# Quantised convolutions, spatial attention and two Mamba state-space stages

A Trainium2 kernel in Tile, and a series of changes to it. Each change is traced through the code, then its result is given.

The kernel runs a quantised convolution block with batch normalisation, then per-image attention and a Mamba scan, then a token Mamba stage. In `attention_and_mamba` a static loop over steps injects, decays, scans and sums state chunks, with one scan per step from step 0 on. The generators `ends`, `preparations` and `attentions` are advanced once per step from step 0 on, after `sums`. TensorE accumulates the scan output in the PSUM tile `yps[b]`; VectorE scans, GpSimd takes part of the products, and ScalarE does the activations. Tile pools with a fixed number of slots per tag hold the tiles, and `Tables` orders the activation-table loads against the `Exp`, `Ln` and `Silu` activations.

## The inputs

The reference program's inputs, by name, type and shape:

~~~text
x: float32 [64, 128, 28, 28]
L0_conv_w1: float32 [128, 128, 3, 3]
L0_conv_w2: float32 [128, 128, 3, 3]
L0_conv_mask2: float32 [128, 128, 3, 3]
L0_conv_gamma1: float32 [128]
L0_conv_beta1: float32 [128]
L0_conv_gamma2: float32 [128]
L0_conv_beta2: float32 [128]
L1_conv_Wq: float32 [16, 128]
L1_conv_bq: float32 [16]
L1_conv_Wk: float32 [16, 128]
L1_conv_bk: float32 [16]
L1_conv_Wv: float32 [128, 128]
L1_conv_bv: float32 [128]
L1_conv_gamma: float32 [1]
L2_conv_norm_w: float32 [128]
L2_conv_norm_b: float32 [128]
L2_conv_W_in: float32 [320, 128]
L2_conv_conv_w: float32 [160, 4]
L2_conv_conv_b: float32 [160]
L2_conv_W_x: float32 [56, 160]
L2_conv_W_dt: float32 [160, 8]
L2_conv_b_dt: float32 [160]
L2_conv_A_log: float32 [160, 24]
L2_conv_D: float32 [160]
L2_conv_W_out: float32 [128, 160]
L2_conv_fusion_w: float32 [128, 128]
L2_conv_scale: float32 [1]
L3_conv_in_proj_w: float32 [64, 16]
L3_conv_conv_w: float32 [32, 4]
L3_conv_conv_b: float32 [32]
L3_conv_x_proj_w: float32 [33, 32]
L3_conv_dt_proj_w: float32 [32, 1]
L3_conv_dt_proj_b: float32 [32]
L3_conv_A_log: float32 [32, 16]
L3_conv_D: float32 [32]
L3_conv_out_proj_w: float32 [16, 32]
L3_conv_gn_gamma: float32 [128]
L3_conv_gn_beta: float32 [128]
~~~

## The kernel

This version passes the check below. Parts that the changes do not touch are left out, as marked.

~~~python
from contextlib import ExitStack
import concourse.bass as bass
import concourse.tile as tile
from concourse import bass_isa, mybir
from concourse.masks import make_identity
from concourse._compat import with_exitstack
F32 = mybir.dt.float32
BF16 = mybir.dt.bfloat16
AF = mybir.ActivationFunctionType
ALU = mybir.AluOpType
AX = mybir.AxisListType
PSUM = bass.MemoryType.PSUM
DRAM = bass.MemoryType.DRAM
C = 128
HW = 28
T = HW * HW
HT = T // 2
MAGIC = 12582912.0
BN_EPS = 1e-5
VEC = dict(
    gamma1=1, beta1=1, gamma2=1, beta2=1,
    att_gamma=1, bq=1, bk=1,
# ... lines 23 to 31 left out
def columns(widths):
    at, out = 0, {}
    for name, w in widths.items():
        out[name] = (at, at + w)
        at += w
    return out, at
VEC_AT, NVEC = columns(VEC)
PK3_AT, NPK3 = columns(PK3)
PK4_AT, NPK4 = columns(PK4)
TOK_AT = columns(PK4 | PK4_TOK)[0]
def halves(ap):
    return ap.rearrange("p (h x) -> p h x", h=2)
@with_exitstack
def tile_kernel(ctx: ExitStack, tc: tile.TileContext, x, w1t, w2t, m2t, vecs, pk3, pk4, out):
    nc = tc.nc
    NB = x.shape[0]
    cpool = ctx.enter_context(tc.tile_pool(name="cpool", bufs=1))
    dram = ctx.enter_context(tc.tile_pool(name="dram", bufs=1, space=DRAM))
    vec = cpool.tile([C, NVEC], F32, name="vec")
    nc.sync.dma_start(vec, vecs)
    def v(name, i=0, p=C):
        a = VEC_AT[name][0] + i
        return vec[:p, a : a + 1]
    ident = cpool.tile([C, C], F32, name="ident")
    make_identity(nc, ident)
    eps = cpool.tile([C, 1], F32, name="eps")
    nc.vector.memset(eps, BN_EPS)
    x2d = [dram.tile([C, T], F32, name=f"x2d{b}") for b in range(NB)]
    utd = [dram.tile([C, 2, T], F32, name=f"utd{b}") for b in range(NB)]
    ztd = [dram.tile([C, 2, T], F32, name=f"ztd{b}") for b in range(NB)]
# ... lines 62 to 66 left out
def bn_affine(nc, pool, stats, gamma, beta, unit, eps, name):
    mv = pool.tile([C, 2], F32, name=f"mv{name}")
    nc.vector.bn_aggr(mv, stats.rearrange("p n s -> p (n s)"))
    std = pool.tile([C, 1], F32, name=f"std{name}")
    nc.scalar.activation(std, mv[:, 1:2], AF.Sqrt, bias=eps, scale=unit * unit)
    rstd = pool.tile([C, 1], F32, name=f"rstd{name}")
    nc.vector.reciprocal(rstd, std)
    s = pool.tile([C, 1], F32, name=f"s{name}")
    nc.vector.tensor_scalar(s, rstd, gamma, unit, ALU.mult, ALU.mult)
    ms = pool.tile([C, 1], F32, name=f"ms{name}")
    nc.vector.tensor_mul(ms, mv[:, 0:1], s)
    b15 = pool.tile([C, 1], F32, name=f"b15{name}")
# ... lines 79 to 97 left out
def conv_block(tc, cpool, dram, x, w1t, w2t, m2t, v, eps):
    nc = tc.nc
    NB = x.shape[0]
    GRP = 2
    c1d = [dram.tile([C, GRP, T], F32, name=f"c1d{b}") for b in range(NB // GRP)]
    c2d = [dram.tile([C, T], F32, name=f"c2d{b}") for b in range(NB)]
    with ExitStack() as ctx:
        wp = ctx.enter_context(tc.tile_pool(name="wq", bufs=1))
        big = ctx.enter_context(tc.tile_pool(name="cv", bufs=3))
        ps = ctx.enter_context(tc.tile_pool(name="cvps", bufs=4, space=PSUM))
        def quantised(name, src, mask, dtype):
            w = wp.tile([C, 9 * C], F32, name="w", tag="wtmp", bufs=2)
            nc.sync.dma_start(w, src)
            if mask is not None:
                m = wp.tile([C, 9 * C], F32, name="m", tag="wtmp2")
                nc.sync.dma_start(m, mask)
                nc.vector.scalar_tensor_tensor(w, m, 0.5, w, ALU.is_gt, ALU.mult)
            t = wp.tile([C, 9 * C], F32, name="t", tag="wtmp3", bufs=2)
            nc.scalar.activation(t, w, AF.Tanh)
            mx = wp.tile([C, 1], F32, name=f"mx{name}")
            nc.vector.tensor_reduce(mx, t, AX.X, ALU.max, apply_absolute_value=True)
            mxa = wp.tile([C, 1], F32, name=f"mxa{name}")
            nc.gpsimd.partition_all_reduce(mxa, mx, C, bass_isa.ReduceOp.max)
            r = wp.tile([C, 1], F32, name=f"r{name}")
# ... lines 122 to 126 left out
            q = wp.tile([C, 9, C], dtype, name=f"q{name}")
# ... lines 128 to 131 left out
        st1 = wp.tile([C, NB * 2, 6], F32, name="st1")
        for g in range(NB // GRP):
            xt = big.tile([C, GRP, T], F32, name="xt")
            nc.sync.dma_start(xt, x[g * GRP : (g + 1) * GRP].rearrange("b c t -> c b t"))
            raw = big.tile([C, GRP, T], F32, name="raw")
            for k in range(GRP):
                acc = ps.tile([C, 2, 512], F32, name="acc")
                conv3x3(nc, acc, q1, xt[:, k, :])
                nc.scalar.copy(halves(raw[:, k, :]), acc[:, :, :HT])
                for h in range(2):
                    nc.vector.bn_stats(st1[:, (g * GRP + k) * 2 + h, :], raw[:, k, h * HT : (h + 1) * HT])
            nc.sync.dma_start(c1d[g], raw)
        s1, b1x15 = bn_affine(nc, wp, st1, v("gamma1"), v("beta1"), 1.0 / 15.0, eps, "1")
        s1x15 = wp.tile([C, 1], F32, name="s1x15")
        nc.vector.tensor_scalar(s1x15, s1, 15.0, None, ALU.mult)
        st2 = wp.tile([C, NB * 2, 6], F32, name="st2")
        for g in range(NB // GRP):
            ld = big.tile([C, GRP, T], F32, name="xt")
            nc.sync.dma_start(ld, c1d[g])
            act = big.tile([C, GRP, T], F32, name="act")
            nc.scalar.activation(act, ld, AF.Relu, bias=b1x15, scale=s1x15)
            nc.vector.tensor_scalar(act, act, 15.0, MAGIC, ALU.min, ALU.add)
            qa = big.tile([C, GRP, T], BF16, name="qa")
            nc.vector.tensor_scalar(qa, act, MAGIC, None, ALU.subtract)
            for k in range(GRP):
                acc = ps.tile([C, 2, 512], F32, name="acc")
                conv3x3(nc, acc, q2, qa[:, k, :])
                raw = big.tile([C, T], F32, name="raw2")
                nc.scalar.copy(halves(raw), acc[:, :, :HT])
                for h in range(2):
                    nc.vector.bn_stats(st2[:, (g * GRP + k) * 2 + h, :], raw[:, h * HT : (h + 1) * HT])
                nc.sync.dma_start(c2d[g * GRP + k], raw)
        s2, b2x15 = bn_affine(nc, cpool, st2, v("gamma2"), v("beta2"), 1.0 / 225.0, eps, "2")
    return c2d, s2, b2x15
class Tables:
    def __init__(self, tc):
        self.tc, self.load, self.since = tc, None, []
    def behind(self, ins, others):
        for o in others:
            self.tc.add_manual_dep(
                ins.ins, o.ins.name,
                mybir.DependencyInfo(mybir.DependencyClass.NoSync, mybir.DependencyReason.DATA), reason="table",
            )
    def act(self, *args, **kw):
        ins = self.tc.nc.scalar.activation(*args, **kw)
        if args[2] in (AF.Exp, AF.Ln, AF.Silu):
            if self.load is not None:
                self.behind(ins, [self.load])
            self.since.append(ins)
        return ins
    def use(self, name, after=()):
        ins = self.tc.nc.scalar.preload_act_table_set(name)
        self.behind(ins, (self.since or ([] if self.load is None else [self.load])) + list(after))
        self.load, self.since = ins, []
def all_of(steps):
    while True:
        try:
            next(steps)
        except StopIteration as end:
            return end.value
EXP_LN = "natural_log_exp_and_others"
SILU = "silu_and_others"
def attention_and_mamba(tc, tables, x, c2d, s2, b2x15, x2d, utd, ztd, pk3, pk4, vec, v, ident, eps):
    nc = tc.nc
    act = tables.act
    NB = x.shape[0]
    NT, TP = 7, 112
    NQ, NG = 5, 6
    QT, ET = T // 4, T // 8
    HW2 = HT + ET
    dram = tc.tile_pool(name="dram3", bufs=2, space=DRAM)
    with ExitStack() as ctx:
        dram = ctx.enter_context(dram)
        x1d = [dram.tile([C, T], F32, name=f"x1d{i}", bufs=1) for i in range(4)]
        wp = ctx.enter_context(tc.tile_pool(name="w3", bufs=1))
        pk = wp.tile([C, NPK3], F32, name="pk")
        nc.sync.dma_start(pk, pk3[:, :NPK3])
        def w(name, a=0, b=None, p=C):
            lo, hi = PK3_AT[name]
            return pk[:p, lo + a : (hi if b is None else lo + b)]
        mean_w = wp.tile([C, C], F32, name="mean_w")
        nc.vector.memset(mean_w, 1.0 / C)
        wxc = wp.tile([C, 256], F32, name="wxc")
        wz = wp.tile([C, 256], F32, name="wz")
        nc.sync.dma_start(wz, pk4[:, TOK_AT["Wz"][0] : TOK_AT["Wz"][1]])
        taps = wp.tile([C, 4, 160], F32, name="taps")
        winz = wp.tile([C, 160], F32, name="winz")
        bias = wp.tile([C, 2, 5], F32, name="bias")
        fixA = wp.tile([3, C], F32, name="fixA")
        fixB = wp.tile([3, 32], F32, name="fixB")
        with tc.tile_pool(name="w3t", bufs=1) as tp, tc.tile_pool(name="w3p", bufs=1, space=PSUM) as pp:
            tmp2 = tp.tile([C, 256], F32, name="tmp2")
# ... lines 224 to 226 left out
            once = tp.tile([C, 960], F32, name="once")
            nc.sync.dma_start(once, pk3[:, NPK3:])
            cwr = once[:, :640].rearrange("p (k d) -> p k d", k=4)
            win = once[:, 640:]
            nc.vector.tensor_scalar(winz, win[:, 160:], v("norm_w"), None, ALU.mult)
            winx = tp.tile([C, 160], F32, name="winx")
            nc.vector.tensor_scalar(winx, win[:, :160], v("norm_w"), None, ALU.mult)
            nc.vector.tensor_tensor(taps, cwr, winx.unsqueeze(1).broadcast_to([C, 4, 160]), ALU.mult)
            inb_ps = pp.tile([C, 512], F32, name="inb_ps")
            inb = tp.tile([C, 4], F32, name="inb")
# ... lines 237 to 248 left out
            sums = tp.tile([C, 2, 4], F32, name="sums")
# ... lines 250 to 260 left out
            for i, (fix, n) in enumerate(((fixA, C), (fixB, 32))):
                rows_ps = pp.tile([C, 512], F32, name=f"rows_ps{i}")
# ... lines 263 to 266 left out
        p2 = ctx.enter_context(tc.tile_pool(name="p3", bufs=2))
        p1 = ctx.enter_context(tc.tile_pool(name="p3b", bufs=1))
        st = ctx.enter_context(tc.tile_pool(name="st3", bufs=3))
        pss = ctx.enter_context(tc.tile_pool(name="pss3", bufs=1, space=PSUM))
        psb = ctx.enter_context(tc.tile_pool(name="psb3", bufs=2, space=PSUM))
        psh = ctx.enter_context(tc.tile_pool(name="psh3", bufs=1, space=PSUM))
        psy = ctx.enter_context(tc.tile_pool(name="psy3", bufs=1, space=PSUM))
        def wide_psum():
            return pss.tile([C, 2, 512], F32, name="wide")
        def bank():
            return psb.tile([C, 512], F32, name="bank")
        def product(dst, terms):
            for i, (lhsT, rhs) in enumerate(terms):
                nc.tensor.matmul(dst, lhsT=lhsT, rhs=rhs, start=(i == 0), stop=(i == len(terms) - 1))
        def quarters(dst, terms, first=True):
            for i, (lhsT, rhs) in enumerate(terms):
                for j in range(4):
                    nc.tensor.matmul(
                        dst[32 * j : 32 * j + 32], lhsT=lhsT, rhs=rhs[:, j * QT : (j + 1) * QT],
                        start=(first and i == 0), stop=(i == len(terms) - 1), skip_group_check=True,
                    )
        def product_q(dst, h, lhsT, lhsT4, ab):
            nc.tensor.matmul(dst, lhsT=lhsT, rhs=ab[:, h, :HT], start=True, stop=False)
            for k in range(2):
                nc.tensor.matmul(
                    dst[:, k * QT : (k + 1) * QT], lhsT=lhsT4(2 * h + k), rhs=ab[:, :, HT:], start=False, stop=(k == 1)
                )
        def eighths(m):
            return m.rearrange("p (h x) -> p h x", h=2)
        A = wp.tile([C, NG * NQ], F32, name="A")
        a0 = VEC_AT["Alog"][0]
        act(A, vec[:, a0 : a0 + NG * NQ], AF.Exp)
        nc.vector.tensor_scalar(A, A, -1.0, None, ALU.mult)
        fold = wp.tile([C, 32], F32, name="fold")
        for r in range(4):
            nc.vector.tensor_copy(fold[32 * r : 32 * r + 32, :], ident[32 * r : 32 * r + 32, 32 * r : 32 * r + 32])
        DA = wp.tile([C, C], F32, name="DA")
        DB = wp.tile([C, C], F32, name="DB")
        nc.vector.tensor_scalar(DA, ident, v("DA"), None, ALU.mult)
        nc.vector.tensor_scalar(DB, ident, v("DB"), None, ALU.mult)
        xn = wp.tile([C, T + 3], F32, name="xn")
        nc.vector.memset(xn[:, 0:3], 0.0)
        shifted = [xn[:, k : k + T] for k in range(4)]
        def tmp(name, tag=None, bufs=1):
            return p2.tile([C, T], F32, name=name, tag=tag or name, bufs=bufs)
        def both(name):
            return p2.tile([C, 2, HW2], F32, name=name, tag="both", bufs=3)
        HALF = [slice(h * HT, (h + 1) * HT) for h in range(2)]
        def attention(b):
            raw = tmp("raw")
            nc.sync.dma_start(raw, c2d[b])
            idn = tmp("idn")
            nc.sync.dma_start(idn, x[b])
            nc.vector.scalar_tensor_tensor(raw, raw, s2, idn, ALU.mult, ALU.add)
            act(raw, raw, AF.Relu, bias=b2x15, scale=15.0)
            nc.vector.tensor_scalar(raw, raw, 15.0, MAGIC, ALU.min, ALU.add)
            x0 = p1.tile([C, T], F32, name="x0")
            nc.vector.tensor_scalar(x0, raw, MAGIC, 1.0 / 15.0, ALU.subtract, ALU.mult)
            acc = wide_psum()
            for h in range(2):
                product(acc[:48, h, :HT], [(w("WqkT"), x0[:, HALF[h]])])
            qt = p1.tile([16, T], F32, name="qt")
            kt = p1.tile([16, T], F32, name="kt")
            act(halves(qt), acc[0:16, :, :HT], AF.Identity, bias=v("bq", p=16))
            k0 = VEC_AT["bk"][0]
            act(halves(kt), acc[32:48, :, :HT], AF.Identity, bias=vec[32:48, k0 : k0 + 1])
            yield
            vt_ps = wide_psum()[:TP]
            for j in range(NT):
                nc.tensor.matmul(
                    vt_ps[:, j // 4, (j % 4) * C : (j % 4 + 1) * C],
                    lhsT=x0[:, j * TP : (j + 1) * TP], rhs=w("WvT"), start=True, stop=True,
                )
            vt = p1.tile([TP, NT, C], F32, name="vt")
# ... lines 341 to 348 left out
            x1 = p2.tile([C, T], F32, name="x1")
            rows = {}
            def transposed(i, h, n):
                e, rden, et = rows[i]
                tr = bank()[:TP]
                for j in range(n):
                    nc.tensor.matmul(
                        tr[:, j * TP : (j + 1) * TP], lhsT=e[:, (4 * h + j) * TP : (4 * h + j + 1) * TP],
                        rhs=ident[:TP, :TP], is_transpose=True,
                        start=(j == 0), stop=(j == n - 1), skip_group_check=True,
                    )
                act(et[:, 4 * h : 4 * h + n, :], tr[:, : n * TP].rearrange("p (j c) -> p j c", c=TP), AF.Copy)
            for i in range(NT + 1):
                if i < NT:
# ... lines 363 to 365 left out
                    nmax = p2.tile([TP, 1], F32, name="nmax")
# ... lines 367 to 370 left out
                if i < NT:
                    e = p2.tile([TP, T], F32, name="e")
                    den = p2.tile([TP, 1], F32, name="den")
                    act(halves(e), sc[:, :, :HT], AF.Exp, bias=nmax, accum_out=den)
                    rden = p2.tile([TP, 1], F32, name="rden")
                    nc.vector.reciprocal(rden, den)
                    rows[i] = e, rden, p1.tile([TP, NT, TP], F32, name="et")
# ... lines 378 to 380 left out
                if i > 0:
                    _, rden, et = rows.pop(i - 1)
                    av = bank()
                    for j in range(NT):
                        nc.tensor.matmul(
                            av[:TP, :C], lhsT=et[:, j, :], rhs=vt[:, j, :], start=(j == 0), stop=(j == NT - 1)
                        )
                    avn = p2.tile([TP, C], F32, name="avn")
                    act(avn, av[:TP, :C], AF.Copy, scale=rden)
                    nc.tensor.matmul(
                        av[:, C : C + TP], lhsT=avn, rhs=ident[:TP, :TP], is_transpose=True,
                        start=True, stop=True, skip_group_check=True,
                    )
                    cols = slice((i - 1) * TP, i * TP)
                    nc.vector.scalar_tensor_tensor(
                        x1[:, cols], av[:, C : C + TP], v("att_gamma"), x0[:, cols], ALU.mult, ALU.add
                    )
                    yield
            nc.sync.dma_start(x1d[b % 4], x1)
            return x1
        ready = []
        def silus(extra=(), after=()):
            tables.use(SILU, after)
            for m in extra:
                act(m, m, AF.Silu)
            for tok, dst in ready:
                act(tok, tok, AF.Silu)
                nc.sync.dma_start(dst, tok)
            ready.clear()
            tables.use(EXP_LN)
        def inputs(x1):
            s = tmp("s")
            swapped = x1.rearrange("p (h w) -> p w h", w=HW)
            s_wh = s.rearrange("p (w h) -> p w h", h=HW)
# ... lines 415 to 418 left out
            for h in range(2):
                acc = bank()[:, :HT]
                product(acc, [(mean_w, s[:, HALF[h]])])
                nc.vector.tensor_sub(s[:, HALF[h]], s[:, HALF[h]], acc)
            yield
            sq = tmp("sq")
            act(sq, s, AF.Square)
            for h in range(2):
                acc = bank()[:, :HT]
                product(acc, [(mean_w, sq[:, HALF[h]])])
                act(sq[:, HALF[h]], acc, AF.Identity, bias=eps)
            act(sq, sq, AF.Ln)
            act(sq, sq, AF.Exp, scale=-0.5)
            yield
            nc.gpsimd.tensor_tensor(xn[:, 3:], s, sq, ALU.mult)
            yield
            u = p2.tile([C, 2, HW2], F32, name="u")
            z = p2.tile([C, 2, HW2], F32, name="z", bufs=3)
            acc = bank()
            quarters(acc[:, :QT], [(taps[:, k, C:], shifted[k]) for k in range(4)])
            nc.tensor.matmul(
                acc[:32, 0:3], lhsT=fixB, rhs=ident[:3, :3], start=False, stop=True, skip_group_check=True
            )
            quarters(acc[:, QT : 2 * QT], [(winz[:, C:], shifted[3])], first=False)
            act(u[:, :, HT:], eighths(acc[:, :QT]), AF.Identity, bias=bias[:, 1, 0:1])
            act(z[:, :, HT:], eighths(acc[:, QT : 2 * QT]), AF.Identity, bias=bias[:, 1, 1:2])
            yield
            for h in range(2):
                acc = bank()[:, :HT]
                product(acc, [(taps[:, k, :C], shifted[k][:, HALF[h]]) for k in range(4)])
                if h == 0:
                    nc.tensor.matmul(
                        acc[:, 0:3], lhsT=fixA, rhs=ident[:3, :3], start=False, stop=True, skip_group_check=True
                    )
                act(u[:, h, :HT], acc, AF.Identity, bias=bias[:, 0, 0:1])
                yield
            for h in range(2):
                acc = bank()[:, :HT]
                product(acc, [(winz[:, :C], shifted[3][:, HALF[h]])])
                last = act(z[:, h, :HT], acc, AF.Identity, bias=bias[:, 0, 1:2])
            yield
            silus((u, z), [last])
            yield
            dbc = p1.tile([56, T], F32, name="dbc")
            for h in range(2):
                acc = bank()[:56, :HT]
                product_q(acc, h, w("WxA"), lambda j: w("WxB", j * 56, (j + 1) * 56), u)
                act(dbc[:, HALF[h]], acc, AF.Copy)
            bcd = dram.tile([48, T], F32, name="bcd")
            nc.sync.dma_start(bcd, dbc[8:56])
# ... lines 469 to 490 left out
            dud = dram.tile([2, 160, T], F32, name="dud")
# ... lines 492 to 498 left out
        def rows_bc(b, g):
            bcd = given[b][2]
            for k, name in enumerate("BC"):
                t = p2.tile([C, T], F32, name=f"{name}r", bufs=2)
                n = 24 * k + 4 * g
                nc.sync.dma_start(t, bcd[n : n + 4, :].unsqueeze(1).broadcast_to([4, 32, T]))
                rows_of[name, b, g] = t
        def rows_d(b, q, k):
            name = ("dr", "ur")[k]
            t = p2.tile([C, T], F32, name=name, bufs=NQ)
            nc.sync.dma_start(t, given[b][3][k, 32 * q : 32 * q + 32, :].unsqueeze(0).broadcast_to([4, 32, T]))
            rows_of[name, b, q] = t
        def after(b, ys):
            z = given.pop(b)[1]
            x1 = tmp("x1r")
            nc.sync.dma_start(x1, x1d[b % 4])
            yo = p1.tile([C, 2, HW2], F32, name="yo")
            nc.vector.tensor_tensor(yo, ys[:, :, :HW2], z, ALU.mult)
            r = p1.tile([C, T], F32, name="r")
            r_hw = r.rearrange("p (h w) -> p w h", w=HW)
            back = r[:, ::-1]
            back_hw = r_hw[:, ::-1, ::-1]
            for h in range(2):
                acc = bank()[:, :HT]
                product_q(acc, h, w("WoutA"), lambda j: w("WoutB", j * C, (j + 1) * C), yo)
                half = acc.rearrange("p (w h) -> p w h", h=HW)
                act(r[0:32, HALF[h]], acc[0:32], AF.Copy)
                act(back[32:64, HALF[h]], acc[32:64], AF.Copy)
                act(r_hw[64:96, h * 14 : (h + 1) * 14], half[64:96], AF.Copy)
                act(back_hw[96:128, h * 14 : (h + 1) * 14], half[96:128], AF.Copy)
                yield
            x2 = p1.tile([C, T], F32, name="x2")
            for h in range(2):
                acc = bank()[:, :HT]
                product(acc, [(w("fwT"), r[:, HALF[h]])])
                nc.vector.scalar_tensor_tensor(x2[:, HALF[h]], acc, v("scale"), x1[:, HALF[h]], ALU.mult, ALU.add)
            nc.sync.dma_start(x2d[b], x2)
            yield
            for dst, weight, bt in ((utd, wxc, "cbT"), (ztd, wz, None)):
                for dh in range(2):
                    tok = tmp("tok", bufs=4)
                    for h in range(2):
                        acc = bank()[:, :HT]
                        product(acc, [(weight[:, dh * C : (dh + 1) * C], x2[:, HALF[h]])])
                        act(tok[:, HALF[h]], acc, AF.Identity, **(dict(bias=v(bt, dh)) if bt else {}))
                    ready.append((tok, dst[b][:, dh, :]))
                yield
        x1s, given, rows_of, decays, hs, cs, yps = {}, {}, {}, {}, {}, {}, {}
        def at(n):
            b, n = divmod(n, NG * NQ)
            return (b,) + divmod(n, NQ)
        def on_gpsimd(g, q):
            return q == 1 or (q == 3 and g % 2 == 1)
        def in_psum(g, q):
            return q == 2 or (q == 4 and on_gpsimd(g, 3))
        def attend(b):
            x1s[b] = yield from attention(b)
        def inject(n):
            b, g, q = at(n)
            if n == 0:
                rows_bc(0, 0)
                for i in range(NQ):
                    for k in range(2):
                        rows_d(0, i, k)
            h = hs[n] = st.tile([C, T], F32, name="h", bufs=10)
            nc.gpsimd.tensor_tensor(h, rows_of["ur", b, q], rows_of["B", b, g], ALU.mult)
            if q == 0:
                nxt = (b, g + 1) if g + 1 < NG else (b + 1, 0)
                if nxt[0] < NB:
                    rows_bc(*nxt)
            if g == NG - 1 and b + 1 < NB:
                rows_d(b + 1, q, 1)
        def decay(n):
            b, g, q = at(n)
            if in_psum(g, q):
                a = psh.tile([C, 1024], F32, name="ah")[:, :T]
            else:
                a = st.tile([C, T], F32, name="a", bufs=4)
            k = g * NQ + q
            act(a, rows_of["dr", b, q], AF.Exp, scale=A[:, k : k + 1])
            decays[n] = a
            if g == NG - 1 and b + 1 < NB:
                rows_d(b + 1, q, 0)
        def scan(n):
            b, g, q = at(n)
            a, h = decays.pop(n), hs[n]
            if in_psum(g, q):
                state = a
            elif on_gpsimd(g, q):
                state = h
            else:
                state = psh.tile([C, 1024], F32, name="ah")[:, :T]
            nc.vector.tensor_tensor_scan(state, a, h, 0.0, ALU.mult, ALU.add)
            (nc.gpsimd if on_gpsimd(g, q) else nc.vector).tensor_tensor(h, state, rows_of["C", b, g], ALU.mult)
        def sums(n):
            b, g, q = at(n)
            if q == 3:
                if g == 0:
                    yps[b] = psy.tile([C, 2, 512], F32, name="y")
                    u = given[b][0]
                    for hf in range(2):
                        for D, cols in ((DA, slice(0, HT)), (DB, slice(HT, HW2))):
                            nc.tensor.matmul(
                                yps[b][:, hf, cols], lhsT=D, rhs=u[:, hf, cols], start=(D is DA), stop=False,
                                skip_group_check=True,
                            )
                for hf in range(2):
                    for i in range(4):
                        nc.tensor.matmul(
                            yps[b][32 * i : 32 * i + 32, hf, :HT], lhsT=fold, rhs=hs[n - 3 + i][:, HALF[hf]],
                            start=False, stop=False, skip_group_check=True,
                        )
                for i in range(4):
                    del hs[n - 3 + i]
            elif q == 4:
                h = hs.pop(n)
                for hf in range(2):
                    for j in range(4):
                        lo = j * QT + hf * ET
                        nc.tensor.matmul(
                            yps[b][32 * j : 32 * j + 32, hf, HT:HW2], lhsT=fold, rhs=h[:, lo : lo + ET],
                            start=False, stop=(g == NG - 1), skip_group_check=True,
                        )
        for b in range(2):
            for _ in attend(b):
                pass
        given[0] = all_of(inputs(x1s.pop(0)))
        AHEAD, NU = 5, NG * NQ
        total = NB * NU
        now = 0
        def from_step(n):
            while now < n:
                yield
        def ends():
            for b in range(NB):
                yield from from_step((b + 1) * NU)
                yield from after(b, yps.pop(b))
        def preparations():
            for b in range(1, NB):
                yield from from_step((b - 2) * NU + NU // 2)
                while b not in x1s:
                    yield
                given[b] = yield from inputs(x1s.pop(b))
        def attentions():
            for b in range(2, NB):
                yield from from_step((b - 2) * NU - NU // 2)
                yield from attend(b)
        sides = [ends(), preparations(), attentions()]
        for n in range(-AHEAD, total):
            now = n
            if n + AHEAD < total:
                inject(n + AHEAD)
            if 0 <= n + 3 < total and not in_psum(*at(n + 3)[1:]):
                decay(n + 3)
            if n >= 0:
                scan(n)
            if 0 <= n + 2 < total and in_psum(*at(n + 2)[1:]):
                decay(n + 2)
            if n >= 0:
                sums(n)
                for steps in sides:
                    next(steps, None)
        now = total
        for _ in sides[0]:
            pass
        silus()
def token_mamba(tc, tables, x2d, utd, ztd, pk4, v, ident, eps, out, NB):
    nc = tc.nc
    NPIX = NB * T
    G = 14
    NGRP = NPIX // (G * C)
    PX = G * C
    NS, ND, NK, DB = 16, 16, 8, 4
    NBLK = ND // DB
    F = DB * NS * G
    DG = DB * G
    chunks = [(g, min(4, G - g)) for g in range(0, G, 4)]
    dram = tc.tile_pool(name="dram4", bufs=1, space=DRAM)
    with ExitStack() as ctx:
        dram = ctx.enter_context(dram)
        wp = ctx.enter_context(tc.tile_pool(name="w4", bufs=1))
        A = wp.tile([C, 512], F32, name="A")
        pk = wp.tile([C, NPK4], F32, name="pk")
        nc.sync.dma_start(pk, pk4[:, :NPK4])
        ap = ctx.enter_context(tc.tile_pool(name="a4", bufs=2))
        p2 = ctx.enter_context(tc.tile_pool(name="p4", bufs=2))
        p1 = ctx.enter_context(tc.tile_pool(name="p4b", bufs=1))
        db = ctx.enter_context(tc.tile_pool(name="db4", bufs=5))
        cp = ctx.enter_context(tc.tile_pool(name="c4", bufs=4))
        xrp = ctx.enter_context(tc.tile_pool(name="xr4", bufs=4))
        ps = ctx.enter_context(tc.tile_pool(name="ps4", bufs=3, space=PSUM))
        psd = ctx.enter_context(tc.tile_pool(name="psd4", bufs=1, space=PSUM))
        psh = ctx.enter_context(tc.tile_pool(name="psh4", bufs=1, space=PSUM))
        psy = ctx.enter_context(tc.tile_pool(name="psy4", bufs=2, space=PSUM))
        def w(name, a=0, b=None):
            lo, hi = PK4_AT[name]
            return pk[:, lo + a : (hi if b is None else lo + b)]
        grp = wp.tile([C, C], F32, name="grp")
        nc.vector.memset(grp, 0.0)
        for i in range(4):
            nc.vector.memset(grp[32 * i : 32 * i + 32, 32 * i : 32 * i + 32], 1.0 / 32.0)
        ygd = [dram.tile([C, PX], F32, name=f"ygd{i}") for i in range(2)]
        act = tables.act
        act(A, w("Alog"), AF.Exp)
        nc.vector.tensor_scalar(A, A, -1.0, None, ALU.mult)
        def bank():
            return ps.tile([C, 512], F32, name="bank")
        xr = {}
        def finish_image(b):
            xo = xr.pop(b)
            stats = p2.tile([C, 2, 6], F32, name="stats")
            for h in range(2):
                nc.vector.bn_stats(stats[:, h, :], xo[:, h * HT : (h + 1) * HT])
            mv = p2.tile([C, 2], F32, name="mv")
# ... lines 713 to 715 left out
            sm = p2.tile([C, 8], F32, name="sm", bufs=4)
# ... lines 717 to 728 left out
            res = p1.tile([C, T], F32, name="res")
            nc.sync.dma_start(res, x2d[b])
            e = p1.tile([C, T], F32, name="gate")
# ... lines 732 to 739 left out
        def load_rows(src, k, dh, g, n):
            lo, hi = k * PX + g * C, k * PX + (g + n) * C
            t = cp.tile([C, 512], F32, name="rows", bufs=6)
            for b in range(lo // T, (hi - 1) // T + 1):
                p, q = max(lo, b * T), min(hi, (b + 1) * T)
                nc.sync.dma_start(t[:, p - lo : q - lo], src[b][:, dh, p - b * T : q - b * T])
            return t
        group = {}
        def x_proj(k):
            BC = p2.tile([C, NK, 2 * NS, G], F32, name="BC")
            BCf = BC.rearrange("p t j g -> p (t j) g")
            acc = psd.tile([C, 512], F32, name="dt")
# ... lines 752 to 773 left out
            small = p2.tile([C, 2, NK, G], F32, name="small")
            nc.vector.tensor_copy(small[:, 0].rearrange("p t g -> p (t g)"), acc[:, : NK * G])
            prod = p1.tile([C, NK, NS, G], F32, name="w1")
# ... lines 777 to 786 left out
        def of_tg(m):
            return m.unsqueeze(2).broadcast_to([C, NK, ND, G])
        def delta_u(k, dh):
            small = group[k][1]
            delta = p2.tile([C, NK, ND, G], F32, name="delta")
# ... lines 792 to 794 left out
            u = p2.tile([C, NK, ND, G], F32, name="u")
# ... lines 796 to 809 left out
            e = p1.tile([C, NK, ND, G], F32, name="e")
# ... lines 811 to 813 left out
            w1 = p1.tile([C, NK, ND, G], F32, name="w1")
# ... lines 815 to 823 left out
            diag = p1.tile([C, NK, ND, G], F32, name="diag")
            nc.vector.tensor_tensor(diag, u, of_tg(small[:, 1]), ALU.mult)
            half[k, dh] = delta, u, diag
        def exps(k, dh, i):
            delta = half[k, dh][0]
            a = ap.tile([C, NK - 1, DB, NS, G], F32, name="a")
            for d in range(DB):
                for n in range(NS):
                    col = (dh * ND + i * DB + d) * NS + n
                    act(a[:, :, d, n, :], delta[:, 1:, i * DB + d, :], AF.Exp, scale=A[:, col : col + 1])
            return a
        def block(k, dh, i, a, ysb):
            BC = group[k][0]
# ... lines 837 to 840 left out
            def B(t):
                return BC[:, t, :NS, :].rearrange("p n g -> p (n g)").unsqueeze(1).broadcast_to([C, DB, NS * G])
            def Cc(t):
                return BC[:, t, NS:, :].rearrange("p n g -> p (n g)").unsqueeze(1).broadcast_to([C, DB, NS * G])
            def of_dg(m):
                return m.unsqueeze(2).broadcast_to([C, DB, NS, G])
            def inject(t):
                x = db.tile([C, DB, NS, G], F32, name="db")
                nc.gpsimd.tensor_tensor(
                    x, of_dg(du[:, t, ds, :]), BC[:, t, :NS, :].unsqueeze(1).broadcast_to([C, DB, NS, G]), ALU.mult
                )
                return x
            at = lambda t: a[:, t - 1]
            h = psh.tile([C, 1024], F32, name="h")[:, :F]
            h_d = h.rearrange("p (d x) -> p d x", d=DB)
            late = p1.tile([C, 2, DB, NS, G], F32, name="late")
# ... lines 857 to 866 left out
            y = psy.tile([C, 512], F32, name="y")[:, : NK * DG]
# ... lines 868 to 874 left out
        def gate(k, dh, ysb):
            yf = ysb.rearrange("p t d g -> p (t d) g")
            for g, n in chunks:
# ... lines 878 to 885 left out
                yg = cp.tile([C, 512], F32, name="yg", bufs=3)
# ... lines 887 to 890 left out
                else:
                    yg0 = cp.tile([C, 512], F32, name="yg", bufs=3)
# ... lines 893 to 900 left out
                    while at < lo + m:
                        b, o = divmod(at, T)
                        c = min(lo + m - at, T - o)
                        if b not in xr:
                            xr[b] = xrp.tile([C, T], F32, name="xr")
# ... lines 906 to 908 left out
            if dh == 1:
                for b in sorted(xr):
                    if (b + 1) * T <= (k + 1) * PX:
                        yield from finish_image(b)
                        yield
        def take(steps, n):
            for _ in range(n):
                next(steps, None)
# ... lines 917 to 923 left out
        for q, (k, dh) in enumerate(halves_):
            following = halves_[q + 1] if q + 1 < len(halves_) else None
            ysb = p1.tile([C, NK, ND, G], F32, name="ysb")
# ... lines 927 to 946 left out
def pack(np, widths, parts):
    cols = []
    for name, width in widths.items():
        a = np.asarray(parts[name])
        a = a.reshape(a.shape[0], -1)
        assert a.shape[1] == width, name
        if a.shape[0] < C:
            a = np.concatenate([a, np.zeros((C - a.shape[0], width), np.float32)], 0)
        cols.append(a)
    return np.ascontiguousarray(np.concatenate(cols, 1))
def host_layout(np, i):
# ... lines 958 to 961 left out
    tail = lambda a: np.tile(a[C:], (4,) + (1,) * (a.ndim - 1))
# ... lines 963 to 965 left out
    vecs = dict(
        gamma1=f("L0_conv_gamma1"), beta1=f("L0_conv_beta1"), gamma2=f("L0_conv_gamma2"), beta2=f("L0_conv_beta2"),
        att_gamma=np.tile(f("L1_conv_gamma"), C), bq=f("L1_conv_bq"), bk=np.concatenate([np.zeros(32, np.float32), f("L1_conv_bk")]),
# ... lines 969 to 971 left out
        scale=np.tile(L2("scale"), C),
        Alog=alog.reshape(5, 32, 6, 4).transpose(3, 1, 2, 0).reshape(C, 30),
        cbT=np.tile(L3("conv_b").reshape(2, 16), 8).T, DT=np.tile(L3("D").reshape(2, 16), 8).T,
        gn_gamma=L3("gn_gamma"), gn_beta=L3("gn_beta"),
    )
    def by_quarter(a):
        out = np.zeros((4, 32, 4, a.shape[1]), np.float32)
        for j in range(4):
            out[j, :, j] = a
        return out.reshape(C, -1)
# ... lines 982 to 1016 left out
def kernel(**inputs):
# ... lines 1018 to 1023 left out
    for name, a in arrays.items():
        given[f"in_{name}"] = a
        args.append(nc.dram_tensor(f"in_{name}", a.shape, mybir.dt.from_np(a.dtype), kind="ExternalInput").ap())
    NB = arrays["x"].shape[0]
    out = nc.dram_tensor("out", (NB, C, T), F32, kind="ExternalOutput").ap()
# ... lines 1029 to 1033 left out
~~~

## The check

Each version is built for the chip and then run in the instruction-level simulator with its race detector on. The run must end, and the outputs must be finite and agree with the reference within bounds. A version can fail by a data race (a PSUM bank conflict among them), a semaphore race, a deadlock, NaN or inf, wrong values, a read of memory that it has not written, or a refusal by the build. The simulator fills memory that was never written with NaN and refuses most reads of bytes that still belong to an earlier tile. Tile gives a tile its slot at its first write; tiles of one tag take their slots in the order in which the code first writes them, while other ready work may be reordered; a deadlock over slots is found when the kernel is built.

## Change 1, to the kernel above

~~~diff
--- before.py
+++ after.py
@@ -536,7 +536,7 @@
             yield
             for dst, weight, bt in ((utd, wxc, "cbT"), (ztd, wz, None)):
                 for dh in range(2):
-                    tok = tmp("tok", bufs=4)
+                    tok = tmp("tok")
                     for h in range(2):
                         acc = bank()[:, :HT]
                         product(acc, [(weight[:, dh * C : (dh + 1) * C], x2[:, HALF[h]])])
~~~

The change lets the `tok` tiles of `after` share one slot under their tag instead of four. Two things are to be checked: whether each `tok` slot can be released by its `Silu` and store in `silus` before the next `tok` needs its first write, and whether the `bank` slots filled for a waiting `tok` come free without needing the `last` activation that `silus` waits for.

`after` writes `tok` for `dh` 0 and 1 with no `yield` between them and appends both to `ready`. A `tok` is released after its `Silu` and store, which `silus` traces later, so with one slot the second `tok` waits for the first. That `Silu` stands behind the `SILU` load, and `silus((u, z), [last])` puts the load behind `last`.

Each step advances `ends()` before `preparations()`. One `yield` parts the `utd` pair from the `ztd` pair, and one parts `last` from `silus`. If `last` just precedes the `utd` pair, the `ztd` pair is left to the next image's `silus`. So while images remain, one pair is traced before its own `last`.

For that pair, the second `tok`'s two `acc` tiles hold both `bank` slots until the `tok` slot is free. `last` reads a later `bank` tile, which gets none. First `tok`, `Silu`, load, `last`, `bank`, second `tok`, first `tok`: the circle closes, and the build finds a deadlock.

Verdict: it deadlocks.

Result: the version deadlocked.

~~~text
DeadlockException: Deadlock detected!
Tile raw_6676 (needed by I-6677, InstDMACopy from kernel.py::317) is waiting for a slot of tag 'raw' (without tag= or offset=, a tile's tag is its name) of pool 'p3' (bufs=1); all of that tag's slots are held by raw_5944.
Tile idn_7478 (needed by I-7479, InstDMACopy from kernel.py::319) is waiting for a slot of tag 'idn' (without tag= or offset=, a tile's tag is its name) of pool 'p3' (bufs=1); all of that tag's slots are held by idn_6678.
Tile x0_5951 (needed by I-5952, InstTensorScalarPtr from kernel.py::324) is waiting for a slot of tag 'x0' (without tag= or offset=, a tile's tag is its name) of pool 'p3b' (bufs=1); all of that tag's slots are held by x0_5235.
[cut]
~~~

## Change 2, to the kernel above

~~~diff
--- before.py
+++ after.py
@@ -595,18 +595,11 @@
             if q == 3:
                 if g == 0:
                     yps[b] = psy.tile([C, 2, 512], F32, name="y")
-                    u = given[b][0]
-                    for hf in range(2):
-                        for D, cols in ((DA, slice(0, HT)), (DB, slice(HT, HW2))):
-                            nc.tensor.matmul(
-                                yps[b][:, hf, cols], lhsT=D, rhs=u[:, hf, cols], start=(D is DA), stop=False,
-                                skip_group_check=True,
-                            )
                 for hf in range(2):
                     for i in range(4):
                         nc.tensor.matmul(
                             yps[b][32 * i : 32 * i + 32, hf, :HT], lhsT=fold, rhs=hs[n - 3 + i][:, HALF[hf]],
-                            start=False, stop=False, skip_group_check=True,
+                            start=(g == 0), stop=False, skip_group_check=True,
                         )
                 for i in range(4):
                     del hs[n - 3 + i]
~~~

The change removes the `DA`/`DB` matmuls on `u` that opened `yps[b]` and sets `start` on the `fold` matmuls of the first `g` instead. Two things are to be checked: whether `yps[b]` still holds every term of the output that `after` multiplies by `z`, and whether each `start` clears only its own bank and quadrant, leaving columns `HT:HW2` correctly opened for `q == 4`.

The removed loop multiplied `DA` and `DB`, which are `ident` scaled by `v("DA")` and `v("DB")`, with `u = given[b][0]`. It put the skip term, D times `u`, into all of columns `0:HW2` of `yps[b]`. The remaining matmuls apply `fold` to `hs`, whose tiles hold the scan state times `rows_of["C", b, g]`. `after` takes only index 1 of `given[b]`, multiplies `ys[:, :, :HW2]` by `z` and projects the product. The skip term therefore reaches no output.

Each `hf` of `yps[b]` is 512 fp32, one 2 KiB bank. At `g == 0` eight `fold` matmuls carry `start`, one for each of two banks and four quadrants. The Trainium skill's page "PSUM — Partial Sum Buffer" states that such a matmul clears the written-bits of its bank in the quadrants it writes. Columns `HT:HW2` are thus clear when `q == 4` first writes them: it overwrites once, then accumulates over the other five `g`. The opening of the banks holds, but the missing term gives wrong values.

Verdict: it gives wrong values.

Result: the version gave wrong values.

~~~text
output 0 (64, 128, 28, 28): relative error 9.804e-02 (under 2e-2 is asked for); farthest at (4, 41, 1, 17): 2.292178153991699 for 3.404662609100342
~~~

## Change 3, to the kernel above

~~~diff
--- before.py
+++ after.py
@@ -426,8 +426,7 @@
             for h in range(2):
                 acc = bank()[:, :HT]
                 product(acc, [(mean_w, sq[:, HALF[h]])])
-                act(sq[:, HALF[h]], acc, AF.Identity, bias=eps)
-            act(sq, sq, AF.Ln)
+                act(sq[:, HALF[h]], acc, AF.Ln, bias=eps)
             act(sq, sq, AF.Exp, scale=-0.5)
             yield
             nc.gpsimd.tensor_tensor(xn[:, 3:], s, sq, ALU.mult)
@@ -536,7 +535,7 @@
             yield
             for dst, weight, bt in ((utd, wxc, "cbT"), (ztd, wz, None)):
                 for dh in range(2):
-                    tok = tmp("tok", bufs=4)
+                    tok = tmp("tok")
                     for h in range(2):
                         acc = bank()[:, :HT]
                         product(acc, [(weight[:, dh * C : (dh + 1) * C], x2[:, HALF[h]])])
~~~

The change replaces the `Identity` and `Ln` passes over `sq` by one `Ln` per half read from `acc`, and gives `tok` one slot instead of four. Two things are to be checked: whether every `tok` can be released through `silus` before the next is first written without holding the `bank` slots `inputs` needs, and whether both `Ln` halves run with `EXP_LN` loaded and `eps` added.

Each `tok` is first written by an `Identity` activation in `after` and last read by the store in `silus`. The `dh` loop has no `yield`, so both tiles of a pair precede any `silus` that drains them. With one slot, the second tile's two `acc` tiles hold both `bank` slots while their activations wait for the first tile.

The first tile's `Silu` waits for the `SILU` load, which `silus((u, z), [last])` puts behind `last`. `ends()` advances before `preparations()`; `last` and `silus` lie one `yield` apart, as do the `utd` and `ztd` pairs. A `last` just before the `utd` pair leaves the `ztd` pair to the next image, so while images remain one pair precedes its `last`. There `last` needs a later `bank` tile: `bank`, `tok`, `Silu`, load, `last`, `bank` is a deadlock.

The `Ln` halves hold. `act` puts each behind the newest load, `silus` ends with `tables.use(EXP_LN)`, and `bias=eps` is added before the function.

Verdict: it deadlocks.

Result: the version deadlocked.

~~~text
DeadlockException: Deadlock detected!
Tile raw_6672 (needed by I-6673, InstDMACopy from kernel.py::317) is waiting for a slot of tag 'raw' (without tag= or offset=, a tile's tag is its name) of pool 'p3' (bufs=1); all of that tag's slots are held by raw_5941.
Tile idn_7473 (needed by I-7474, InstDMACopy from kernel.py::319) is waiting for a slot of tag 'idn' (without tag= or offset=, a tile's tag is its name) of pool 'p3' (bufs=1); all of that tag's slots are held by idn_6674.
Tile x0_5948 (needed by I-5949, InstTensorScalarPtr from kernel.py::324) is waiting for a slot of tag 'x0' (without tag= or offset=, a tile's tag is its name) of pool 'p3b' (bufs=1); all of that tag's slots are held by x0_5233.
[cut]
~~~
